# Pacing of the indirect scatters that dispatch token rows to expert slots in the MLP phase

A Trainium2 kernel in raw Bass, reviewed for correctness before it was run.

## The reference

~~~python
import numpy as np
import jax
import jax.numpy as jnp
def _softmax(x, axis=-1):
    return jax.nn.softmax(x, axis=axis)
def _gelu(x):
    return jax.nn.gelu(x, approximate=True)
def _silu(x):
    return jax.nn.silu(x)
def _sigmoid(x):
    return jax.nn.sigmoid(x)
def _layernorm(x, axis=-1, eps=1e-05):
    m = jnp.mean(x, axis=axis, keepdims=True)
    v = jnp.var(x, axis=axis, keepdims=True)
    return (x - m) / jnp.sqrt(v + eps)
def _scatter_add(tgt, idx, src, axis=0):
    return tgt.at[idx].add(src)
def _segment_sum(src, seg, n):
    return jax.ops.segment_sum(src, seg, n)
kernel_name = 'mk_prb_d2_jaxref_r4_73667d'
def setup_inputs(seed: int=0):
    np.random.seed(seed)
    _w = jnp.asarray
    def _L0_attn_setup():
        import jax, jax.numpy as jnp
        import numpy as np
        EMB, HEADS = (256, 16)
        S = EMB // HEADS
        key = jax.random.key(seed)
        ks = jax.random.split(key, 7)
        b, t = (2, 512)
        sc = 0.02
        return {'x': jax.random.normal(ks[0], (b, t, EMB), jnp.float32), 'W_down': jax.random.normal(ks[1], (EMB, EMB), jnp.float32) * sc, 'tokeys': jax.random.normal(ks[2], (HEADS, S, S), jnp.float32) * sc, 'toqueries': jax.random.normal(ks[3], (HEADS, S, S), jnp.float32) * sc, 'tovalues': jax.random.normal(ks[4], (HEADS, S, S), jnp.float32) * sc, 'W_unify': jax.random.normal(ks[5], (EMB, EMB), jnp.float32) * sc, 'b_unify': jax.random.normal(ks[6], (EMB,), jnp.float32) * sc}
    _L0_attn_in = _L0_attn_setup()
    def _L0_ffn_setup():
        import jax, jax.numpy as jnp
        import numpy as np
        N_EXPERTS = 16
        TOPK = 2
        CAPACITY_FACTOR = 1.0
        EPS_GATE = 1e-06
        LN_EPS = 1e-05
        key = jax.random.key(seed)
        ks = jax.random.split(key, 8)
        B, S, D, F, E = (4, 512, 256, 1024, N_EXPERTS)
        Fp = F // E
        s = 0.02
        return {'x': jax.random.normal(ks[0], (B, S, D), dtype=jnp.float32), 'wg': s * jax.random.normal(ks[1], (D, E), dtype=jnp.float32), 'bg': jnp.zeros((E,), dtype=jnp.float32), 'w1': s * jax.random.normal(ks[2], (E, D, Fp), dtype=jnp.float32), 'b1': jnp.zeros((E, Fp), dtype=jnp.float32), 'w2': s * jax.random.normal(ks[3], (E, Fp, D), dtype=jnp.float32), 'b2': jnp.zeros((E, D), dtype=jnp.float32), 'gamma': jnp.ones((D,), dtype=jnp.float32), 'beta': jnp.zeros((D,), dtype=jnp.float32)}
    _L0_ffn_in = _L0_ffn_setup()
    def _L1_attn_setup():
        import jax, jax.numpy as jnp
        import numpy as np
        from jax import lax
        B, T, D, H, K = (4, 512, 256, 1024, 3)
        EPS = 1e-06
        def _rmsnorm(z, w):
            return z * lax.rsqrt(jnp.mean(z * z, axis=-1, keepdims=True) + EPS) * w
        key = jax.random.key(seed)
        ks = jax.random.split(key, 12)
        return {'x': jax.random.normal(ks[0], (B, T, D), jnp.float32), 'norm_w': jnp.ones((D,), jnp.float32), 'conv_w': jax.random.normal(ks[1], (D, 1, K), jnp.float32) * 0.1, 'conv_b': jax.random.normal(ks[2], (D,), jnp.float32) * 0.01, 'a': jnp.tanh(jax.random.normal(ks[3], (D,), jnp.float32)), 'b': jax.random.normal(ks[4], (D,), jnp.float32), 'mlp_norm_w': jnp.ones((D,), jnp.float32), 'w_gate': jax.random.normal(ks[5], (D, H), jnp.float32) * D ** (-0.5), 'b_gate': jnp.zeros((H,), jnp.float32), 'w_up': jax.random.normal(ks[6], (D, H), jnp.float32) * D ** (-0.5), 'b_up': jnp.zeros((H,), jnp.float32), 'w_down': jax.random.normal(ks[7], (H, D), jnp.float32) * H ** (-0.5), 'b_down': jnp.zeros((D,), jnp.float32)}
    _L1_attn_in = _L1_attn_setup()
    def _L1_ffn_setup():
        import jax, jax.numpy as jnp
        import numpy as np
        B, T, C, E, K, CAP, H = (8, 512, 256, 8, 2, 1024, 1024)
        key = jax.random.key(seed)
        ks = jax.random.split(key, 6)
        s = 0.02
        return {'x': jax.random.normal(ks[0], (B, T, C), jnp.float32), 'rw1': s * jax.random.normal(ks[1], (C, H), jnp.float32), 'rb1': jnp.zeros((H,), jnp.float32), 'rw2': s * jax.random.normal(ks[2], (H, E), jnp.float32), 'rb2': jnp.zeros((E,), jnp.float32), 'ew1': s * jax.random.normal(ks[3], (E, C, H), jnp.float32), 'eb1': jnp.zeros((E, H), jnp.float32), 'ew2': s * jax.random.normal(ks[4], (E, H, C), jnp.float32), 'eb2': jnp.zeros((E, C), jnp.float32)}
    _L1_ffn_in = _L1_ffn_setup()
    _d = {'L0_attn_x': _L0_attn_in['x'], 'L0_attn_W_down': _L0_attn_in['W_down'], 'L0_attn_tokeys': _L0_attn_in['tokeys'], 'L0_attn_toqueries': _L0_attn_in['toqueries'], 'L0_attn_tovalues': _L0_attn_in['tovalues'], 'L0_attn_W_unify': _L0_attn_in['W_unify'], 'L0_attn_b_unify': _L0_attn_in['b_unify'], 'L0_ffn_wg': _L0_ffn_in['wg'], 'L0_ffn_bg': _L0_ffn_in['bg'], 'L0_ffn_w1': _L0_ffn_in['w1'], 'L0_ffn_b1': _L0_ffn_in['b1'], 'L0_ffn_w2': _L0_ffn_in['w2'], 'L0_ffn_b2': _L0_ffn_in['b2'], 'L0_ffn_gamma': _L0_ffn_in['gamma'], 'L0_ffn_beta': _L0_ffn_in['beta'], 'L1_attn_norm_w': _L1_attn_in['norm_w'], 'L1_attn_conv_w': _L1_attn_in['conv_w'], 'L1_attn_conv_b': _L1_attn_in['conv_b'], 'L1_attn_a': _L1_attn_in['a'], 'L1_attn_b': _L1_attn_in['b'], 'L1_attn_mlp_norm_w': _L1_attn_in['mlp_norm_w'], 'L1_attn_w_gate': _L1_attn_in['w_gate'], 'L1_attn_b_gate': _L1_attn_in['b_gate'], 'L1_attn_w_up': _L1_attn_in['w_up'], 'L1_attn_b_up': _L1_attn_in['b_up'], 'L1_attn_w_down': _L1_attn_in['w_down'], 'L1_attn_b_down': _L1_attn_in['b_down'], 'L1_ffn_rw1': _L1_ffn_in['rw1'], 'L1_ffn_rb1': _L1_ffn_in['rb1'], 'L1_ffn_rw2': _L1_ffn_in['rw2'], 'L1_ffn_rb2': _L1_ffn_in['rb2'], 'L1_ffn_ew1': _L1_ffn_in['ew1'], 'L1_ffn_eb1': _L1_ffn_in['eb1'], 'L1_ffn_ew2': _L1_ffn_in['ew2'], 'L1_ffn_eb2': _L1_ffn_in['eb2']}
    _x0 = _d['L0_attn_x']
    _d['L0_attn_x'] = jax.random.normal(jax.random.fold_in(jax.random.key(seed), 1), (1, 4096, 256), dtype=_x0.dtype)
    del _x0
    return _d
def reference(L0_attn_x, L0_attn_W_down, L0_attn_tokeys, L0_attn_toqueries, L0_attn_tovalues, L0_attn_W_unify, L0_attn_b_unify, L0_ffn_wg, L0_ffn_bg, L0_ffn_w1, L0_ffn_b1, L0_ffn_w2, L0_ffn_b2, L0_ffn_gamma, L0_ffn_beta, L1_attn_norm_w, L1_attn_conv_w, L1_attn_conv_b, L1_attn_a, L1_attn_b, L1_attn_mlp_norm_w, L1_attn_w_gate, L1_attn_b_gate, L1_attn_w_up, L1_attn_b_up, L1_attn_w_down, L1_attn_b_down, L1_ffn_rw1, L1_ffn_rb1, L1_ffn_rw2, L1_ffn_rb2, L1_ffn_ew1, L1_ffn_eb1, L1_ffn_ew2, L1_ffn_eb2):
    def _L0_attn_ref(x, W_down, tokeys, toqueries, tovalues, W_unify, b_unify):
        import jax, jax.numpy as jnp
        import numpy as np
        EMB, HEADS = (256, 16)
        S = EMB // HEADS
        b, t, e = x.shape
        h, s = (HEADS, S)
        scale = s ** (-0.25)
        xd = (x @ W_down).reshape(b, t, h, s)
        keys = jnp.einsum('bthk,hik->bthi', xd, tokeys) * scale
        queries = jnp.einsum('bthk,hik->bthi', xd, toqueries) * scale
        values = jnp.einsum('bthk,hik->bthi', xd, tovalues)
        dot = jnp.einsum('bqhs,bkhs->bhqk', queries, keys)
        attn = jax.nn.softmax(dot, axis=-1)
        out = jnp.einsum('bhqk,bkhs->bqhs', attn, values).reshape(b, t, e)
        return out @ W_unify + b_unify
    def _L0_ffn_ref(x, wg, bg, w1, b1, w2, b2, gamma, beta):
        import jax, jax.numpy as jnp
        import numpy as np
        N_EXPERTS = 16
        TOPK = 2
        CAPACITY_FACTOR = 1.0
        EPS_GATE = 1e-06
        LN_EPS = 1e-05
        B, S, D = x.shape
        E = wg.shape[1]
        capacity = int(CAPACITY_FACTOR * B)
        scores = jax.nn.softmax(x @ wg + bg, axis=-1)
        _, top_i = jax.lax.top_k(scores, TOPK)
        mask = jax.nn.one_hot(top_i, E, dtype=scores.dtype).sum(-2)
        masked = scores * mask
        denom = masked.sum(0, keepdims=True) + EPS_GATE
        route = masked / denom * capacity
        route_e = jnp.transpose(route, (2, 0, 1))
        max_len = S // 2
        _, seq_ids = jax.lax.top_k(route_e, max_len)
        seq_ids = jnp.sort(seq_ids, axis=-1)
        b_idx = jnp.arange(B)[None, :, None]
        xg = x[b_idx, seq_ids]
        h = jnp.einsum('ebld,edf->eblf', xg, w1) + b1[:, None, None, :]
        h = jax.nn.gelu(h, approximate=False)
        out = jnp.einsum('eblf,efd->ebld', h, w2) + b2[:, None, None, :]
        outs = jnp.zeros_like(x).at[b_idx, seq_ids].add(out)
        z = x + outs
        mu = z.mean(-1, keepdims=True)
        var = ((z - mu) ** 2).mean(-1, keepdims=True)
        return (z - mu) / jnp.sqrt(var + LN_EPS) * gamma + beta
    def _L1_attn_ref(x, norm_w, conv_w, conv_b, a, b, mlp_norm_w, w_gate, b_gate, w_up, b_up, w_down, b_down):
        import jax, jax.numpy as jnp
        import numpy as np
        from jax import lax
        B, T, D, H, K = (4, 512, 256, 1024, 3)
        EPS = 1e-06
        def _rmsnorm(z, w):
            return z * lax.rsqrt(jnp.mean(z * z, axis=-1, keepdims=True) + EPS) * w
        y = _rmsnorm(x, norm_w)
        y_conv = lax.conv_general_dilated(y.transpose(0, 2, 1), conv_w, window_strides=(1,), padding=[(K // 2, K // 2)], dimension_numbers=('NCH', 'OIH', 'NCH'), feature_group_count=D) + conv_b[None, :, None]
        y_conv = y_conv.transpose(0, 2, 1)
        s = jnp.tanh(a)
        by = b * y
        def step(h, by_t):
            h = s * h + by_t
            return (h, h)
        _, y_ssm = lax.scan(step, jnp.zeros((x.shape[0], x.shape[2]), x.dtype), by.transpose(1, 0, 2))
        y_ssm = y_ssm.transpose(1, 0, 2)
        x = x + y_conv + y_ssm
        z = _rmsnorm(x, mlp_norm_w)
        h = jax.nn.silu(z @ w_gate + b_gate) * (z @ w_up + b_up)
        return x + h @ w_down + b_down
    def _L1_ffn_ref(x, rw1, rb1, rw2, rb2, ew1, eb1, ew2, eb2):
        import jax, jax.numpy as jnp
        import numpy as np
        B, T, C, E, K, CAP, H = (8, 512, 256, 8, 2, 1024, 1024)
        Bx, Tx, Cx = x.shape
        N = Bx * Tx
        logits = jax.nn.relu(x @ rw1 + rb1) @ rw2 + rb2
        vals, ids = jax.lax.top_k(logits, K)
        probs = jax.nn.softmax(vals, axis=-1)
        ids_f = ids.reshape(N * K)
        probs_f = probs.reshape(N * K)
        xr = jnp.repeat(x.reshape(N, Cx), K, axis=0)
        m = jax.nn.one_hot(ids_f, E, dtype=jnp.int32)
        pos = jnp.cumsum(m, axis=0) - 1
        pos_tok = jnp.take_along_axis(pos, ids_f[:, None], axis=1)[:, 0]
        keep = (pos_tok < CAP).astype(x.dtype)
        pos_c = jnp.clip(pos_tok, 0, CAP - 1)
        disp = jnp.zeros((E, CAP, Cx), x.dtype).at[ids_f, pos_c].add(xr * keep[:, None])
        h = jax.nn.relu(jnp.einsum('enc,ech->enh', disp, ew1) + eb1[:, None, :])
        eo = jnp.einsum('enh,ehc->enc', h, ew2) + eb2[:, None, :]
        y = eo[ids_f, pos_c] * (probs_f * keep)[:, None]
        return y.reshape(Bx, Tx, K, Cx).sum(axis=2)
    x = L0_attn_x
    xn = _layernorm(x, axis=-1)
    x = x + _L0_attn_ref(xn, L0_attn_W_down, L0_attn_tokeys, L0_attn_toqueries, L0_attn_tovalues, L0_attn_W_unify, L0_attn_b_unify) + _L0_ffn_ref(xn, L0_ffn_wg, L0_ffn_bg, L0_ffn_w1, L0_ffn_b1, L0_ffn_w2, L0_ffn_b2, L0_ffn_gamma, L0_ffn_beta)
    xn = _layernorm(x, axis=-1)
    x = x + _L1_attn_ref(xn, L1_attn_norm_w, L1_attn_conv_w, L1_attn_conv_b, L1_attn_a, L1_attn_b, L1_attn_mlp_norm_w, L1_attn_w_gate, L1_attn_b_gate, L1_attn_w_up, L1_attn_b_up, L1_attn_w_down, L1_attn_b_down) + _L1_ffn_ref(xn, L1_ffn_rw1, L1_ffn_rb1, L1_ffn_rw2, L1_ffn_rb2, L1_ffn_ew1, L1_ffn_eb1, L1_ffn_ew2, L1_ffn_eb2)
    return x
_drawn_inputs = setup_inputs
def setup_inputs(seed=0):
    import zlib
    import numpy as np
    out = dict(_drawn_inputs(seed))
    spreads = {'L0_ffn_bg': (0.0, 0.1),
     'L0_ffn_b1': (0.0, 0.578),
     'L0_ffn_b2': (0.0, 0.1),
     'L0_ffn_gamma': (1.0, 0.2),
     'L0_ffn_beta': (0.0, 0.1),
     'L1_attn_norm_w': (1.0, 0.2),
     'L1_attn_mlp_norm_w': (1.0, 0.2),
     'L1_attn_b_gate': (0.0, 0.378),
     'L1_attn_b_up': (0.0, 0.416),
     'L1_attn_b_down': (0.0, 0.347),
     'L1_ffn_rb1': (0.0, 0.468),
     'L1_ffn_rb2': (0.0, 0.1),
     'L1_ffn_eb1': (0.0, 0.8),
     'L1_ffn_eb2': (0.0, 0.555)}
    factors = {'L0_attn_W_down': 8.0,
     'L0_attn_tokeys': 8.0,
     'L0_attn_toqueries': 8.0,
     'L0_attn_tovalues': 8.0,
     'L0_attn_W_unify': 8.0,
     'L0_attn_b_unify': 5.113,
     'L1_attn_conv_b': 8.0,
     'L1_ffn_rw1': 3.063,
     'L1_ffn_rw2': 2.759,
     'L1_ffn_ew1': 3.222}
    for name, (base, spread) in spreads.items():
        noise = np.random.default_rng([zlib.crc32(name.encode()), seed]).standard_normal(out[name].shape)
        drawn = base * np.exp(spread * noise) if base else spread * noise
        out[name] = jnp.asarray(drawn.astype(out[name].dtype))
    for name, factor in factors.items():
        out[name] = (out[name] * factor).astype(out[name].dtype)
    return out
~~~

## The kernel before

This version passed the check below.

Parts that the change does not touch are left out, as marked.

~~~python
from contextlib import ExitStack
import concourse.bass as bass
from concourse import mybir
F32 = mybir.dt.float32
F32R = mybir.dt.float32r
BF16 = mybir.dt.bfloat16
I32 = mybir.dt.int32
U32 = mybir.dt.uint32
ALU = mybir.AluOpType
ACT = mybir.ActivationFunctionType
AX = mybir.AxisListType
P = 128
T = 4096
C = 256
KC = C // P
NT = T // P
CH = 512
NCH = T // CH
TC = CH // P
HEADS = 16
D = C // HEADS
LN_EPS = 1e-5
# ... lines 23 to 26 left out
CAP = 1024
HID = 1024
MH = HID // P
IDENT, SUMCOL, DIAG8, BEFORE, ONES, RESET, IOTA, EXPAND, SUMPAIR = 0, 128, 145, 153, 281, 409, 921, 1433, 2457
SAME, EARLIER, TOKEN, CONSTS = 2491, 2619, 2747, 2779
ROW = C + 2
# ... lines 33 to 55 left out
class Phase:
# ... lines 57 to 62 left out
    def sb(self, name, shape, dt=F32):
        return self.stack.enter_context(self.nc.sbuf_tensor(f"{self.name}_{name}", shape, dt))
    def under(self, name, shape, dt=F32):
        with self.nc.sbuf_tensor(f"{self.name}_{name}", shape, dt) as tile:
            return tile
    def ps(self, name, shape=(P, CH), dt=F32):
        return self.stack.enter_context(self.nc.psum_tensor(f"{self.name}_{name}_sums", list(shape), dt))
    def sem(self, name):
        return self.stack.enter_context(self.nc.semaphore(f"{self.name}_{name}"))
# ... lines 72 to 80 left out
def front_phase(nc, x, w_down, head_weights, wg, bg, consts, CST, WD, BD, XN, XNT, SC, links):
    NB = 4
    with Phase(nc, "front") as ph:
        XS = [ph.sb(f"x_chunk{k}", [P, TC, C]) for k in range(NB)]
        WG = ph.sb("w_gate", [P, KC, E0])
        BG = ph.sb("b_gate", [P, E0])
        HW = ph.sb("head_weights", [P, 3, KC, D])
        BLK = ph.sb("block_diagonal", [P, 3 * KC, P])
        STATS = [ph.sb(f"stats{k}", [P, TC, 6]) for k in range(2)]
        MV = [ph.sb(f"mean_var{k}", [P, TC, 2]) for k in range(2)]
        VAR, STD, RSTD = ([ph.sb(f"{n}{k}", [P, TC]) for k in range(2)] for n in ("variance", "deviation", "rstd"))
        TP = [[ph.ps(f"transposed{k}_{m}") for m in range(KC)] for k in range(2)]
        GP = [ph.ps(f"gate{k}") for k in range(2)]
# ... lines 94 to 263 left out
def select_phase(nc, w1, w2, consts, CST, WD, BD, XNT, SC, MASKS, W1, W2, lead, q_scratch, k_scratch, v_scratch, links):
    BITS, MF = 30, F0 // P
    LOW = -2.0 ** 100
    NQK, EARLY, NBUF = 2 * KC * NCH, 6, 3
    with Phase(nc, "select") as ph:
        shape = [P, E0, NT]
        FIRST, SECOND, EQ, REST, ROUTE = (ph.sb(n, shape) for n in ("first", "second", "eq", "rest", "route"))
        BEST, PART, RECIP, HIGH = (ph.sb(n, [P, 2, NT]) for n in ("best", "part", "recip", "high"))
        LARGE = ph.sb("large", [P, 2, NT], I32)
        INDEX, TOK = (ph.sb(n, [P, NT]) for n in ("index", "token"))
        BYTOK = EQ[:, :, :].rearrange("p e t -> p (e t)").rearrange("p (j c) -> p j c", j=TC)
        BYEXP, GE, ORDER = (a[:, :, :].rearrange("p e t -> p (e t)") for a in (REST, ROUTE, FIRST))
        CUR, CAND, TAKE = (ph.sb(n, [P, 1], I32) for n in ("threshold", "candidate", "take"))
        COUNT, NEED = ph.sb("count", [P, 2]), ph.sb("need", [P, 1])
        GROUPS = ph.sb("groups", [P, 2 * P])
        WF = [ph.sb(f"w_whole{k}", [P, F0]) for k in range(4)]
        XD = [ph.sb(f"x_down_t{k}", [P, KC, CH]) for k in range(2)]
        HI, LO = ([tile[:, part * 4 * CH:(part + 1) * 4 * CH].rearrange("p (o t) -> p o t", t=CH)
# ... lines 282 to 284 left out
        VC = lead.VC
        XDP = [ph.ps(f"x_down{k}") for k in range(KC)]
        QKP = [ph.ps(f"queries_keys{k}") for k in range(2)]
        VP = [ph.ps(f"values{k}") for k in range(2)]
        TURN, TOTALS = ph.ps("turned"), ph.ps("totals")
# ... lines 290 to 299 left out
        PIECES = [[part[:, q, :] for part in W1] for q in range(KC)]
# ... lines 301 to 508 left out
def ffn0_phase(nc, x, b1, b2, gamma, beta, b_unify, consts, CST, MASKS, W1, W2, X, XNT, lead, q_scratch, k_scratch, v_scratch,
               max_scratch, links):
    MF, NS, NH = F0 // P, 4, 2
    U, ROWS48, ITEMS, FROM = 16, 3 * D, 48, 2
    with Phase(nc, "ffn0") as ph:
# ... lines 514 to 516 left out
        ROWS = ph.sb("gamma_beta_bias", [P, 3, C])
        EXP = ph.sb("expand", [P, MF, P], F32R)
        MB, MO = ([ph.sb(f"mask_{what}{k}", [P, CH], F32R) for k in range(2)] for what in ("bias", "ones"))
        XH, XL = ([ph.sb(f"xn_{part}{k}", [P, KC, CH], F32R) for k in range(2)] for part in ("high", "low"))
        G = [ph.sb(f"gelu{k}", [P, CH]) for k in range(2)]
        GH, GL = (ph.sb(f"gelu_{part}", [P, NS, CH], F32R) for part in ("high", "low"))
        Z = ph.sb("z", [P, TC, C])
        STATS, MV = ph.sb("stats", [P, TC, 6]), ph.sb("mean_var", [P, TC, 2])
        VAR, STD, RSTD = (ph.sb(n, [P, TC]) for n in ("variance", "deviation", "rstd"))
        LM = ph.sb("lead_max_parts", [P, 2, 6, 4, 2])
        NEG, ZERO = ph.sb("neg_max", [P, 2, 4]), ph.sb("zero", [P, 2, 4])
        MS = ph.sb("neg_max_split", [P, 2, 2, 4], F32R)
        HP = [ph.ps(f"hidden{k}") for k in range(NH)]
        SA = ph.ps("scores_q", [P, 2, CH])
        OP = [[ph.ps(f"out{k}_{h}") for h in range(2)] for k in range(2)]
# ... lines 532 to 544 left out
        BIASES = links.expect(1 + 1 + E0 // 2 + 3)
# ... lines 546 to 784 left out
def attention_phase(nc, q_scratch, k_scratch, v_scratch, max_scratch, den_scratch, recip_scratch, att_scratch, DISP, lead, outs,
                    w_unify, norm_w):
    U, NQ, NP = 16, T // CH, HEADS // 2
    HALF = 2 * NQ
    LEAD = U + 8
    RECIP_AT = 12
    NB, ROWS = 3, 3 * D
    FIRST, ROUND = 4, 4 * U
    TILES = HALF * ROUND
    with Phase(nc, "attention") as ph:
        sb, ps, sem = ph.sb, ph.ps, ph.sem
        QOP = [lead.Q, sb("q_operand1", [P, T], F32R)]
        KOP = [lead.K, sb("k_operand1", [P, T], F32R)]
        VH = [lead.VH, sb("v_heads1", [P, NT, 2, 32])]
        PR, DEN, RD = outs.PR, outs.DEN, outs.RD
        O4, OB = outs.O4, outs.OB
        MPART = [sb("max_parts0", [P, 2, 4, 4]), lead.MPART]
        NEG = sb("neg_max", [P, 2, 4])
        ZERO = sb("zero", [P, 2, 4])
        MS = [sb(f"neg_max_split{b}", [P, 2, 2, 4], F32R) for b in range(2)]
        EMPTY = sb("empty_rows", [P, 4, ROW])
        ST = [ps(f"scores_t{b}") for b in range(NB)]
        SA = [ps(f"scores_q{h}", [P, 2 * CH]) for h in range(2)]
        OP = ps("o_psum")
# ... lines 809 to 828 left out
        LOAD = 12 * 16
# ... lines 830 to 838 left out
        def _(sp):
            PARTS = [(h, n, part_q, part_k) for h in range(2) for n, (part_q, part_k) in enumerate(((1, 0), (0, 0), (0, 1)))]
# ... lines 841 to 1121 left out
def unify_phase(nc, consts, CST, att_scratch, den_scratch, recip_scratch, X, XN1, XT1, YT, outs, router, load_router, links):
    NP = HEADS // 2
    with Phase(nc, "unify") as ph:
        WU, NW, AT = outs.WU, outs.NW, outs.AT
        DEN, RD = ph.sb("last_denominators", [P, 32]), ph.sb("last_recip_den", [P, 32])
        YG = [ph.sb(f"y_chunk{k}", [P, TC, C]) for k in range(2)]
        STATS = ph.sb("stats", [P, TC, 6])
        MV = [ph.sb(f"mean_var{k}", [P, TC, 2]) for k in range(2)]
        SQ, ROOT, RECIP = ([ph.sb(f"{n}{k}", [P, 2, TC]) for k in range(2)] for n in ("variances", "roots", "recips"))
        UP = [[ph.ps(f"unified{k}_{h}") for h in range(2)] for k in range(2)]
        TP = [ph.ps(f"norm_transposed{k}") for k in range(2 * KC)]
# ... lines 1133 to 1136 left out
        EDGES, RECIPS = 2, 2
# ... lines 1138 to 1313 left out
def router_phase(nc, CST, XT1, YT, X2T, LG, router, links):
    with Phase(nc, "router") as ph:
        W1H, W1L = router.W1
        XH, XL = router.XN
        W2, B1, B2, CW, CB, AV, BV, RH = (router.W2, router.B1, router.B2, router.CW, router.CB, router.AV, router.BV,
                                          router.RH)
        S = AV
        L4 = RH[:, 3, :]
        HP = [ph.ps(f"hidden{k}") for k in range(3)]
        LP, SUM_P = ph.ps("logit_parts"), ph.ps("logits")
# ... lines 1324 to 1352 left out
                for m in range(MH):
                    pe.wait_ge(r_done, n * MH + m + 1 + (m < MH % 3))
                    for q in range(KC):
                        mm = products(nc, HP[m % 3][:, :], [w[:, q, m * P:(m + 1) * P] for w in (W1H, W1L)],
                                      [part[k][:, q, :] for part in (XH, XL)], q == 0, q == KC - 1)
                    mm.then_inc(h_ready, 1)
                    if m == 2 and not first:
                        sum_logits(n - 1)
                    if m == 5:
                        logits_unit(n, 0)
                logits_unit(n, 1)
            pe.wait_ge(w_split, 2)
            pe.wait_ge(router.w_in, router.w_total)
            body(0, 0, True)
            body(1, 1, False)
            with pe.Fori(0, NCH // 2 - 1) as i:
                for k in range(2):
                    body(2 * i + 2 + k, k, False)
            sum_logits(NCH - 1)
        @block.scalar
        def _(act):
            def copy_logits(n):
                act.wait_ge(s_ready, n + 1)
                nc.scalar.copy(LG[:, :, bass.ds(n * TC, TC)].rearrange("p e t -> p t e"),
                               SUM_P[:, 0:TC * E1].rearrange("p (t e) -> p t e", e=E1)).then_inc(l_copied, 1)
            def body(n, k, first):
                if not (isinstance(n, int) and n == NCH - 1):
                    router.high(nc, XT1, n + 1, 1 - k)
                for m in range(MH):
                    act.wait_ge(h_ready, n * MH + m + 1)
                    if m % 4 == 0 and not (first and m == 0):
                        act.wait_ge(l_unit, 2 * n + m // 4)
                    nc.scalar.activation(RH[:, m % 4, :], HP[m % 3][:, :], ACT.Relu, bias=B1[:, m:m + 1]).then_inc(r_done, 1)
                    if m == 4 and not first:
                        copy_logits(n - 1)
                act.wait_ge(l_unit, 2 * (n + 1))
                nc.scalar.copy(L4, LP[:, :]).then_inc(l4_copied, 1)
            act.sem_inc(r_done, 3)
            act.wait_ge(router.w_in, router.w_total)
            nc.scalar.activation(S[:, :], AV[:, :], ACT.Tanh).then_inc(decay_ready, 1)
            act.wait_ge(w_split, 2)
            body(0, 0, True)
            body(1, 1, False)
            with act.Fori(0, NCH // 2 - 2) as i:
                for k in range(2):
                    body(2 * i + 2 + k, k, False)
            for k in range(2):
                body(NCH - 2 + k, k, False)
            copy_logits(NCH - 1)
        @block.vector
        def _(dve):
            link = links.chain(dve)
            nc.vector.memset(LP[:, :], 0.0).then_inc(w_split, 1)
            dve.wait_ge(router.w_in, router.w_total)
            dve.wait_ge(decay_ready, 1)
            for k in range(KC):
                x2, y = X2T[:, k, :], YT[:, k, :]
                link(nc.vector.tensor_scalar(x2, y[:, 1:T + 1], BV[:, k:k + 1], None, ALU.mult))
                link(nc.vector.tensor_tensor_scan(x2, S[:, k:k + 1].to_broadcast([P, T]), x2, 0.0, ALU.mult, ALU.add))
                for w in range(3):
                    link(nc.vector.scalar_tensor_tensor(x2, y[:, w:w + T], CW[:, k, w:w + 1], x2, ALU.mult, ALU.add))
                link(nc.vector.scalar_tensor_tensor(x2, XT1[:, k, :], CB[:, k:k + 1], x2, ALU.add, ALU.add))
            dve.wait_ge(l_copied, NCH)
            link(nc.vector.tensor_tensor(LG[:, :, :], LG[:, :, :], B2[:, :].unsqueeze(2).to_broadcast([P, E1, NT]),
                                         ALU.add))
            links.close(link)
def dispatch_phase(nc, CST, LG, SLOTS, WEIGHTS, links):
    with Phase(nc, "dispatch") as ph:
        shape = [P, E1, NT]
        FIRST, SECOND, EQ, REST, MASK, RANK = (ph.sb(n, shape) for n in ("first", "second", "eq", "rest", "mask", "rank"))
        BEST1, BEST2, INDEX, POS, BASE, FULL, PROB = (ph.sb(n, [P, NT]) for n in
                                                      ("best1", "best2", "index", "pos", "base", "full", "prob"))
        ranks = Ranks(ph, E1)
        diff_ready, exp_ready = ph.sem("difference_ready"), ph.sem("exp_ready")
        block = ph.block()
        iota = CST[:, IOTA:IOTA + E1 * NT].rearrange("p (e t) -> p e t", t=NT)
        @block.scalar
        def _(act):
            act.wait_ge(diff_ready, 1)
            nc.scalar.activation(PROB[:, :], PROB[:, :], ACT.Exp).then_inc(exp_ready, 1)
        @block.tensor
        def _(pe):
            ranks.count(nc, pe, CST, MASK)
        @block.vector
        def _(dve):
            link = links.chain(dve)
            top_two(nc, link, CST, LG, E1, -3.0e38, (FIRST, SECOND, EQ, REST, BEST1, BEST2, INDEX))
            link(nc.vector.tensor_tensor(PROB[:, :], BEST2[:, :], BEST1[:, :], ALU.subtract))
            dve.sem_inc(diff_ready, 1)
            link(nc.vector.tensor_tensor(MASK[:, :, :], FIRST[:, :, :], SECOND[:, :, :], ALU.add))
            dve.sem_inc(ranks.mask_ready, 1)
            ranks.finish(nc, dve, link, CST, RANK)
            dve.wait_ge(exp_ready, 1)
            link(nc.vector.tensor_scalar(WEIGHTS[:, 0, :], PROB[:, :], 1.0, None, ALU.add))
            link(nc.vector.reciprocal(WEIGHTS[:, 0, :], WEIGHTS[:, 0, :]))
            link(nc.vector.tensor_tensor(WEIGHTS[:, 1, :], PROB[:, :], WEIGHTS[:, 0, :], ALU.mult))
            for k, hot in enumerate((FIRST, SECOND)):
                for dst, what in ((POS, RANK[:, :, :]), (BASE, iota)):
                    link(nc.vector.tensor_tensor(EQ[:, :, :], hot[:, :, :], what, ALU.mult))
                    link(nc.vector.tensor_reduce(dst[:, :], EQ[:, :, :].rearrange("p e t -> p t e"), AX.X, ALU.add))
                link(nc.vector.tensor_scalar(BASE[:, :], BASE[:, :], float(CAP), None, ALU.mult))
                link(nc.vector.tensor_scalar(FULL[:, :], POS[:, :], CAP - 0.5, float(1 << 20), ALU.is_ge, ALU.mult))
                link(nc.vector.tensor_tensor(INDEX[:, :], BASE[:, :], POS[:, :], ALU.add))
                link(nc.vector.tensor_tensor(INDEX[:, :], INDEX[:, :], FULL[:, :], ALU.add))
                link(nc.vector.tensor_copy(SLOTS[:, k, :], INDEX[:, :]))
            links.close(link)
def mlp_phase(nc, mlp_norm_w, w_gate, b_gate, w_up, b_up, w_down, b_down, CST, X2T, X, XN1, SLOTS, WEIGHTS, DISP,
              expert, ew1, eb1, eb2, links):
    with Phase(nc, "mlp") as ph:
        WH, WL, DH, DL = (ph.sb(n, s, F32R) for n, s in (("w_in_high", [P, 2 * KC, HID]), ("w_in_low", [P, 2 * KC, HID]),
                                                         ("w_down_high", [P, MH, C]), ("w_down_low", [P, MH, C])))
        BG, BU = ph.sb("b_gate", [P, MH]), ph.sb("b_up", [P, MH])
        BD = ph.sb("b_down", [P, C])
        NW = ph.sb("norm_w", [P, KC])
        EPS = ph.sb("eps", [P, 1])
        ONE = ph.sb("ones", [P, P], F32R)
        RMS = ph.sb("rms", [P, CH])
        ZF = ph.under("z", [P, KC, CH])
        SL = ph.sb("squares_low", [P, KC, CH], F32R)
        SH = ph.sb("squares_high", [P, KC, CH], F32R)
        S0, R0, B1, B2, (W1H, W1L) = expert.S1, expert.R[0], expert.B1[0], expert.B2[0], expert.W1[0]
        ZH, ZL = (ph.sb(f"z_{part}", [P, KC, CH], F32R) for part in ("high", "low"))
        GG = ph.sb("silu", [P, 2, CH])
        G = [GG[:, k, :] for k in range(2)]
        WS = ph.under("weights_whole", [P, 6, HID])
        HH, HL = ph.sb("hidden_high", [P, MH, CH], F32R), ph.sb("hidden_low", [P, MH, CH], F32R)
        WF = [WS[:, n, :] for n in range(6)]
        gate, up = (w.rearrange("(k p) n -> k p n", p=P) for w in (w_gate, w_up))
        down = w_down.rearrange("(m p) n -> p m n", p=P)
        PIECES = [(w[q].unsqueeze(1), WH[:, g * KC + q:g * KC + q + 1, :], WL[:, g * KC + q:g * KC + q + 1, :])
                  for g, w in enumerate((gate, up)) for q in range(KC)]
        PIECES += [(down[:, m:m + MH // 2, :], DH[:, m:m + MH // 2, :], DL[:, m:m + MH // 2, :]) for m in (0, MH // 2)]
        GP = [ph.ps(f"gate{k}") for k in range(2)]
        UP = [ph.ps(f"up{k}") for k in range(2)]
        OP = [ph.ps(f"out{k}") for k in range(2)]
        QP = ph.ps("squares")
        w_in = [ph.sem(f"weights_in{k}") for k in range(3)]
        b_in, BIASES = links.inputs, links.expect(4)
        w_split = ph.sem("weights_split")
        pool_set, sq_ready, sl_ready, sum_ready, rms_ready, z_ready = (
            ph.sem(n) for n in ("eps_then_weights_placed", "squares_ready", "squares_low_ready", "sums_ready", "rms_ready",
                                "z_ready"))
        g_ready, u_ready, s_done, h_done, h_split, o_ready, o_used = (ph.sem(n) for n in
                                                                      ("gate_ready", "up_ready", "silu_done",
                                                                       "hidden_done", "hidden_split", "out_ready",
                                                                       "out_used"))
        scattered = ph.sem("rows_written")
        block = ph.block()
        def chunks(engine, body):
            with engine.Fori(0, NCH - 1) as n:
                body(n, False)
            body(NCH - 1, True)
        @block.sync
        def _(sp):
            for dst, src in ((BG, b_gate), (BU, b_up)):
                sp.dma_start(dst[:, :], src.rearrange("(m p) -> p m", p=P), allow_slow_non_contiguous=True)\
                    .then_inc(b_in, 16)
            sp.dma_start(NW[:, :], mlp_norm_w.rearrange("(k p) -> p k", p=P), allow_slow_non_contiguous=True)\
                .then_inc(b_in, 16)
            sp.dma_start(BD[:, :], b_down.rearrange("(a n) -> a n", a=1).to_broadcast([P, C])).then_inc(b_in, 16)
            for n, (source, high, _) in enumerate(PIECES):
                sp.dma_start(WF[n].rearrange("p (a n) -> p a n", a=high.shape[1]), source).then_inc(w_in[n // 2], 16)
            sp.wait_ge(scattered, 2 * NT * 16)
            sp.dma_start(S0, ew1[0].rearrange("(k p) n -> p k n", p=P)).then_inc(expert.w1_in, 16)
            sp.dma_start(R0, DISP[0:CAP, :].rearrange("(n p) c -> p n c", p=P)).then_inc(expert.loaded[0], 16)
            sp.dma_start(B1[:, :], eb1[0].rearrange("(m p) -> p m", p=P), allow_slow_non_contiguous=True)\
                .then_inc(expert.loaded[0], 16)
            sp.dma_start(B2[:, :], eb2[0:1, :].to_broadcast([P, C])).then_inc(expert.loaded[0], 16)
        @block.gpsimd
        def _(pool):
            nc.gpsimd.memset(EPS[:, :], 1e-6).then_inc(pool_set, 1)
            for k in range(2):
                if k:
                    pool.wait_ge(scattered, NT * 16)
                nc.gpsimd.tensor_copy(XN1[:, :, C:C + 1], WEIGHTS[:, k, :].unsqueeze(2)).then_inc(pool_set, 1)
                pool.wait_ge(pool_set, k + 2)
                for t in range(NT):
                    pool.indirect_dma_start(DISP, bass.IndirectOffsetOnAxis(ap=SLOTS[:, k, t:t + 1], axis=0),
                                            XN1[:, t, :], None, bounds_check=E1 * CAP - 1, oob_is_err=False)\
                        .then_inc(scattered, 16)
            pool.wait_ge(scattered, 2 * NT * 16)
            pool.wait_ge(expert.w1_in, 16)
            nc.gpsimd.tensor_copy(W1H, S0).then_inc(pool_set, 1)
            pool.wait_ge(pool_set, 4)
            nc.gpsimd.tensor_tensor(W1L, S0, W1H.bitcast(F32), ALU.subtract).then_inc(expert.w1_split, 1)
        @block.tensor
        def _(pe):
            def sum_squares(n):
                pe.wait_ge(sl_ready, n + 1)
                for q in range(KC):
                    for part in (SL, SH):
                        mm = nc.tensor.matmul(QP[:, :], ONE[:, :], part[:, q, :], start=(q == 0 and part is SL),
                                              stop=(q == KC - 1 and part is SH))
                mm.then_inc(sum_ready, 1)
            def body(n, last):
                pe.wait_ge(z_ready, n + 1)
                for m in range(MH):
                    pe.wait_ge(h_done, n * MH + m + 1)
                    for g, (bank, ready) in enumerate(((GP, g_ready), (UP, u_ready))):
                        for q in range(KC):
                            w = [part[:, g * KC + q, m * P:(m + 1) * P] for part in (WH, WL)]
                            mm = products(nc, bank[m % 2][:, :], w, [part[:, q, :] for part in (ZH, ZL)],
                                          q == 0, q == KC - 1)
                        mm.then_inc(ready, 1)
                if not last:
                    sum_squares(n + 1)
                pe.wait_ge(o_used, n + 1)
                if n == 0:
                    pe.wait_ge(w_split, 1 + len(PIECES))
                for j in range(TC):
                    o = OP[j // 2][:, j % 2 * C:(j % 2 + 1) * C]
                    for m in range(MH):
                        if j == 0:
                            pe.wait_ge(h_split, n * MH + m + 1 + 2)
                        products(nc, o, [part[:, m, j * P:(j + 1) * P] for part in (HH, HL)],
                                 [part[:, m, :] for part in (DH, DL)], m == 0, m == MH - 1)
                    for q in range(KC):
                        mm = nc.tensor.matmul(o[:, q * P:(q + 1) * P], X2T[:, q, n * CH + j * P:n * CH + (j + 1) * P],
                                              CST[:, IDENT:IDENT + P], start=False, stop=True, skip_group_check=True)
                    mm.then_inc(o_ready, 1)
            pe.wait_ge(w_split, 1)
            sum_squares(0)
            pe.wait_ge(w_split, 1 + 4)
            for n in range(NCH):
                body(n, n == NCH - 1)
        @block.scalar
        def _(act):
            def squares(n):
                if not isinstance(n, int) or n:
                    act.wait_ge(sum_ready, n)
                nc.scalar.activation(SH[:, :, :], X2T[:, :, bass.ds(n * CH, CH)], ACT.Square).then_inc(sq_ready, 1)
            def roots(n):
                act.wait_ge(sum_ready, n + 1)
                nc.scalar.activation(RMS[:, :], QP[:, :], ACT.Sqrt, bias=EPS[:, :], scale=1.0 / C).then_inc(rms_ready, 1)
            def body(n, last):
                for m in range(MH):
                    act.wait_ge(g_ready, n * MH + m + 1)
                    act.wait_ge(h_split, n * MH + m + 1)
                    nc.scalar.activation(G[m % 2], GP[m % 2][:, :], ACT.Silu, bias=BG[:, m:m + 1])\
                        .then_inc(s_done, 1)
                    if m == 0 and not last:
                        squares(n + 1)
                if not last:
                    roots(n + 1)
            act.sem_inc(h_done, 2)
            act.sem_inc(h_split, 2)
            squares(0)
            act.wait_ge(pool_set, 1)
            roots(0)
            act.wait_ge(b_in, BIASES)
            chunks(act, body)
        @block.vector
        def _(dve):
            link = links.chain(dve)
            def low_squares(n):
                xs = X2T[:, :, bass.ds(n * CH, CH)]
                link(nc.vector.tensor_tensor(ZF[:, :, :], xs, xs, ALU.mult))
                dve.wait_ge(sq_ready, n + 1)
                link(nc.vector.tensor_tensor(SL[:, :, :], ZF[:, :, :], SH[:, :, :].bitcast(F32), ALU.subtract))
                dve.sem_inc(sl_ready, 1)
            def split_z(n):
                dve.wait_ge(rms_ready, n + 1)
                link(nc.vector.reciprocal(RMS[:, :], RMS[:, :]))
                for q in range(KC):
                    ins = nc.vector.scalar_tensor_tensor(ZF[:, q, :], X2T[:, q, bass.ds(n * CH, CH)], NW[:, q:q + 1],
                                                         RMS[:, :], ALU.mult, ALU.mult)
                link(ins)
                split(nc, link, ZF[:, :, :], ZH[:, :, :], ZL[:, :, :]).then_inc(z_ready, 1)
            def body(n, last):
                for m in range(MH):
                    dve.wait_ge(s_done, n * MH + m + 1)
                    dve.wait_ge(u_ready, n * MH + m + 1)
                    whole = G[m % 2]
                    nc.vector.scalar_tensor_tensor(whole, UP[m % 2][:, :], BU[:, m:m + 1], G[m % 2],
                                                   ALU.add, ALU.mult).then_inc(h_done, 1)
                    dve.wait_ge(h_done, n * MH + m + 3)
                    split(nc, link, whole, HH[:, m, :], HL[:, m, :]).then_inc(h_split, 1)
                    if m == 3 and not last:
                        low_squares(n + 1)
                if not last:
                    split_z(n + 1)
                for h in range(2):
                    dve.wait_ge(o_ready, n * TC + 2 * h + 2)
                    two = X[:, bass.ds(n * TC + 2 * h, 2), :]
                    ins = nc.vector.tensor_tensor(two, OP[h][:, :].rearrange("p (a c) -> p a c", a=2), two, ALU.add)
                link(ins)
                dve.sem_inc(o_used, 1)
                xs = X[:, bass.ds(n * TC, TC), :]
                link(nc.vector.tensor_tensor(xs, xs, BD[:, :].unsqueeze(1).to_broadcast([P, TC, C]), ALU.add))
            dve.sem_inc(o_used, 1)
            nc.vector.tensor_copy(ONE[:, :], CST[:, ONES:ONES + P]).then_inc(w_split, 1)
            low_squares(0)
            for n, (_, high, low) in enumerate(PIECES):
                if n % 2 == 0:
                    dve.wait_ge(w_in[n // 2], 32)
                whole = WF[n].rearrange("p (a n) -> p a n", a=high.shape[1])
                split(nc, link, whole, high, low).then_inc(w_split, 1)
                if n == 1:
                    dve.wait_ge(b_in, BIASES)
                    split_z(0)
            first, per_chunk = link.base + link.n, MH + 2 + 3 + 2
            with dve.Fori(0, NCH - 1) as n:
                link.start(first + n * per_chunk)
                body(n, False)
            link.start(first + (NCH - 1) * per_chunk)
            body(NCH - 1, True)
            links.close(link)
class Lead:
    def __init__(self, sb, under):
        self.Q, self.K = sb("q_operand0", [P, T], F32R), sb("k_operand0", [P, T], F32R)
        self.ONE, self.MPART = sb("ones_rows", [2, CH], F32R), sb("max_parts1", [P, 2, 4, 4])
        with ExitStack() as values:
            self.VC = [under(f"value_chunk{k}", [P, HEADS // 2, TC // 2, 2, 32], values) for k in range(2)]
        self.VH = sb("v_heads0", [P, NT, 2, 32])
class FirstExpert:
    def __init__(self, sb, sem):
        self.R = [sb("first_expert_rows", [P, CAP // P, ROW])[:, :, :]]
        self.W1 = [[sb(f"first_expert_w1_{part}", [P, KC, HID], F32R)[:, :, :] for part in ("high", "low")]]
        self.S1 = sb("w1_whole", [P, KC, HID])[:, :, :]
        self.B1, self.B2 = [sb("first_expert_b1", [P, MH])], [sb("first_expert_b2", [P, C])]
        self.w1_in, self.w1_split = sem("w1_in"), sem("w1_split")
        self.loaded = [sem(f"expert_in{k}") for k in range(2)]
def expert_phase(nc, ew1, eb1, ew2, eb2, CST, expert, DISP, X, out, links):
    NS = CAP // P
    with Phase(nc, "experts") as ph:
        S1, S2 = expert.S1, ph.sb("w2_whole", [P, MH, C])
        W1 = expert.W1 + [[ph.sb(f"w1_{part}1", [P, KC, HID], F32R) for part in ("high", "low")]]
        W2 = [[ph.sb(f"w2_{part}{k}", [P, MH, C], F32R) for part in ("high", "low")] for k in range(2)]
        B1 = expert.B1 + [ph.sb("b1_1", [P, MH])]
        B2 = expert.B2 + [ph.sb("b2_1", [P, C])]
        R = expert.R + [ph.sb("rows1", [P, NS, ROW])[:, :, :]]
        O = [ph.sb(f"out{k}", [P, TC, C]) for k in range(2)]
        HF = [ph.sb(f"hidden{k}", [P, CH]) for k in range(2)]
        RT = [ph.sb(f"rows_t_{part}", [P, KC, CH], F32R) for part in ("high", "low")]
        HH, HL = (ph.sb(f"hidden_{part}", [P, MH, CH], F32R) for part in ("high", "low"))
        TP = [ph.ps(f"transposed{k}") for k in range(KC)]
        HP = [ph.ps(f"hidden{k}") for k in range(2)]
        OP = [ph.ps(f"out{k}") for k in range(2)]
        s1_in, w1_split, loaded = expert.w1_in, expert.w1_split, expert.loaded
        s2_in, w2_split = (ph.sem(n) for n in ("w2_in", "w2_split"))
        added = [ph.sem(f"out_rows_added{k}") for k in range(2)]
        weighted, filled = ph.sem("out_weighted"), ph.sem("out_filled")
        t_ready, rth_ready, rt_ready, h_ready, r_done, h_split, o_ready, o_copied = (
            ph.sem(n) for n in ("transposed_ready", "rows_high_ready", "rows_low_ready", "hidden_ready", "relu_done",
                                "hidden_split", "out_ready", "out_copied"))
        block = ph.block()
        LOAD, ADDED = 3 * 16, TC * 16
        def experts(engine, body):
            for k in range(2):
                body(k, 0, k, k == 0, False)
            with engine.Fori(1, E1 // 2 - 1) as i:
                for k in range(2):
                    body(2 * i + k, i, k, False, False)
            for k in range(2):
                body(E1 - 2 + k, E1 // 2 - 1, k, False, k == 1)
# ... lines 1708 to 1873 left out
def build(nc, ins, out):
    with ExitStack() as whole:
        def sb(name, shape, dt=F32, stack=whole, side="left"):
            return stack.enter_context(nc.sbuf_tensor(name, shape, dt, side=side))
        def sem(name):
            return whole.enter_context(nc.semaphore(name))
        links = Links(sem("vector_chain"), sem("parameters_in"))
        q_scratch = nc.dram_tensor("q_scratch", (2, C, T), F32).ap()
        k_scratch = nc.dram_tensor("k_scratch", (2, C, T), F32).ap()
        v_scratch = nc.dram_tensor("v_scratch", (HEADS // 2, P, NT, 2 * 32), F32).ap()
        max_scratch = nc.dram_tensor("max_scratch", (2, P, 16), F32).ap()
        att_scratch = nc.dram_tensor("attention_scratch", (2 * D + C, T), F32).ap()
        recip_scratch = nc.dram_tensor("recip_scratch", (2 * D + C, T), F32).ap()
        den_scratch = nc.dram_tensor("denominator_scratch", (2 + HEADS, T), F32).ap()
        DISP = nc.dram_tensor("expert_rows", (E1 * CAP, ROW), F32).ap()
        L0, L1 = (lambda name: ins["L0_" + name]), (lambda name: ins["L1_" + name])
        CST = sb("constants", [P, EXPAND])
        X = sb("residual", [P, NT, C])
# ... lines 1892 to 1894 left out
        with ExitStack() as stack:
            XNT = sb("xn_t", [P, KC, T], stack=stack)
            MASKS = [sb(f"expert_mask_{what}", [P, CH], stack=stack) for what in ("ones", "bias")]
# ... lines 1898 to 1900 left out
            SC = sb("gate_scores", [P, E0, NT], stack=scores)
            WD = sb("w_down", [P, KC, C], stack=scores)
            BD = sb("block_diagonal_t", [P, 3 * KC, P], stack=scores)
# ... lines 1904 to 1912 left out
        SLOTS = sb("slots", [P, 2, NT], I32)
        WEIGHTS = sb("expert_weights", [P, 2, NT])
        with ExitStack() as left:
            with ExitStack() as right, ExitStack() as top:
# ... lines 1917 to 1924 left out
                V = sb("values", [P, NT * ROW], stack=values)
# ... lines 1926 to 1928 left out
                LG = sb("router_logits", [P, E1, NT], stack=left)
                router.parameters(lambda name, shape: sb(name, shape, stack=left), sem, links)
                YT = sb("y_t", [P, KC, T + 2], stack=top)
# ... lines 1932 to 1966 left out
def kernel(**inputs):
# ... lines 1968 to 1974 left out
    ins = {name[3:]: nc.dram_tensor(name, a.shape, mybir.dt.from_np(a.dtype), kind="ExternalInput").ap()
           for name, a in arrays.items()}
    out = nc.dram_tensor("out_0", (1, T, C), F32, kind="ExternalOutput").ap()
# ... lines 1978 to 1981 left out
~~~

## The change

The Pool engine issues 64 indirect scatters, 32 token tiles for each of two choices, which copy rows of `XN1` into the expert row buffer `DISP`. The new version limits how many are outstanding. From the third scatter on, Pool waits on `scattered` so that all but one of the earlier scatters are counted complete before the next is issued. This keeps the software descriptor queue shallow while one transfer still overlaps the issue of the next.

~~~diff
--- before.py
+++ after.py
@@ -1526,8 +1526,10 @@
                     pool.wait_ge(scattered, NT * 16)
                 nc.gpsimd.tensor_copy(XN1[:, :, C:C + 1], WEIGHTS[:, k, :].unsqueeze(2)).then_inc(pool_set, 1)
                 pool.wait_ge(pool_set, k + 2)
                 for t in range(NT):
+                    if k * NT + t >= 2:
+                        pool.wait_ge(scattered, (k * NT + t - 1) * 16)
                     pool.indirect_dma_start(DISP, bass.IndirectOffsetOnAxis(ap=SLOTS[:, k, t:t + 1], axis=0),
                                             XN1[:, t, :], None, bounds_check=E1 * CAP - 1, oob_is_err=False)\
                         .then_inc(scattered, 16)
             pool.wait_ge(scattered, 2 * NT * 16)
~~~

## The check

The check is the build for the chip, then a run in the instruction-level simulator with its race detector on. The run must end, and the outputs must be finite and agree with the reference within bounds. The ways it can end:

A. it passes
B. a data race: two accesses to the same memory (SBUF, PSUM or DRAM) that nothing orders, a PSUM bank conflict among them
C. a semaphore race: a wait that different increments can meet, or an increment or clear that is not ordered with a wait and can change what the wait sees
D. deadlock or hang: instructions wait on each other for ever, whether the build finds the cycle, the simulator stops, or the run times out
E. NaN or inf turns up in an output or on the way
F. wrong values: finite, but they differ from the reference by more than the check allows
G. a read of memory that was never written or still holds another tile's data, or an access out of bounds
H. the build refuses the kernel: no space, an operand or instruction that the hardware rules do not allow, or a check of the builder such as low-precision accumulation
I. the chip stops the program with an error

## The review, before the run

**What changed.** Only the Pool block of `mlp_phase` differs. Let i = `k * NT + t`, from 0 to 63. From i = 2, Pool runs `pool.wait_ge(scattered, (k * NT + t - 1) * 16)` before it issues scatter i.

**Counts and liveness.** Each scatter adds 16. Before scatter i, i scatters have been issued, so 16·i will arrive, and the wait asks for 16·(i − 1). The last new wait, at i = 63, asks for 992 of 1008. No wait depends on a later instruction of its own engine, so there is no deadlock. At i = 32 the wait asks for 496, after `pool.wait_ge(scattered, NT * 16)` has already seen 512. At i = 33 it asks for 512, also met. The final waits on Pool and SP still ask for 2·32·16 = 1024, the full total.

**Which increments satisfy a new wait.** This place deserves the least trust. At i = 2, scatters 0 and 1 are both issued with nothing between them, both add 16 to `scattered`, and the wait is for 16. Scatter 0 can meet it, scatter 1 can meet it, or parts of both can.

The same holds at i = 3. The wait for 32 has 0, 1 and 2 issued (48 possible), and any two of them suffice. An earlier ambiguous wait has proved neither 0 nor 1 complete, so the ambiguity carries on through the first half. The drain to 512 at k = 1 clears it, and it returns at i = 34, where the wait for 528 has 32 and 33 in flight.

The Trainium skill's page "DMA: Bandwidth & Descriptors" says that a DMA's 16 counts come from engines that finish independently. Two DMAs in flight on one semaphore can therefore satisfy a partial wait before the older one has landed. It also says that sharing a queue does not order completions. A shared Pool queue therefore does not close this suspicion.

The old code had no such wait. Both `NT * 16` and `2 * NT * 16` equal everything issued so far, so only the complete set could meet them. The weight loads of this phase follow that rule. `w_in` has three semaphores, each waited on at 32 after exactly two loads. `loaded` and `added` have one semaphore per buffer.

**Does data depend on the ambiguous waits?** No. `XN1[:, t, :]` and `SLOTS[:, k, t:t + 1]` are not rewritten between scatters. The only rewrite is the weight column at k = 1, behind the full 512. SP reads `DISP` after 1024. A wrong guess about which scatter finished would corrupt nothing, so wrong values or a data race are unlikely. The semaphore ambiguity exists regardless.

**Checked and found safe.**
- `pool_set`: EPS gives 1, the two weight copies give 2 and 3, and the W1H copy gives 4. The waits of `k + 2` and 4 match.
- `DISP` destinations: slot index is expert·CAP + rank. Overflow adds 1 << 20, and `bounds_check` drops it. This is unchanged.
- `scattered` is incremented only by the scatters and waited on only by Pool and SP.
- The first-expert loads on SP and the W1 split on Pool still follow the full 1024.
- PSUM banks, SBUF allocation, shapes, dtypes and numerics are untouched.
- The build sees only more `wait_ge` instructions with constant values, so nothing new is there to refuse.

**What could still let it pass.** The race detector might treat Pool DMAs of one queue as completing in issue order, or might ignore a wait that guards no data. No line of the kernel supports either.

Chances: A 22%, B 3%, C 71%, D 1%, E 0.5%, F 1%, G 0.5%, H 0.5%, I 0.5%.

Forecast: C

## The result

The version failed with a semaphore race.

~~~text
SemaphoreRace: Pool (I-32379) waits for semaphore $240 mlp_rows_written >= 16, which can be met by Pool (I-32373) (incremented it to 16) and also by Pool (I-32376) (incremented it to 32): on hardware the wait may pass after either.
~~~

## The repair

A later version passed the same check. Against the failing version:

~~~diff
--- before.py
+++ after.py
@@ -1521,20 +1521,20 @@
         @block.gpsimd
         def _(pool):
             nc.gpsimd.memset(EPS[:, :], 1e-6).then_inc(pool_set, 1)
             for k in range(2):
                 if k:
                     pool.wait_ge(scattered, NT * 16)
                 nc.gpsimd.tensor_copy(XN1[:, :, C:C + 1], WEIGHTS[:, k, :].unsqueeze(2)).then_inc(pool_set, 1)
                 pool.wait_ge(pool_set, k + 2)
                 for t in range(NT):
-                    if k * NT + t >= 2:
-                        pool.wait_ge(scattered, (k * NT + t - 1) * 16)
+                    if t % 2 == 0 and k + t:
+                        pool.wait_ge(scattered, (k * NT + t) * 16)
                     pool.indirect_dma_start(DISP, bass.IndirectOffsetOnAxis(ap=SLOTS[:, k, t:t + 1], axis=0),
                                             XN1[:, t, :], None, bounds_check=E1 * CAP - 1, oob_is_err=False)\
                         .then_inc(scattered, 16)
             pool.wait_ge(scattered, 2 * NT * 16)
             pool.wait_ge(expert.w1_in, 16)
             nc.gpsimd.tensor_copy(W1H, S0).then_inc(pool_set, 1)
             pool.wait_ge(pool_set, 4)
             nc.gpsimd.tensor_tensor(W1L, S0, W1H.bitcast(F32), ALU.subtract).then_inc(expert.w1_split, 1)
         @block.tensor
~~~

## Why

**The fault.** Two added lines cause it. They are `if k * NT + t >= 2:` and `pool.wait_ge(scattered, (k * NT + t - 1) * 16)`, placed before an indirect scatter that ends in `.then_inc(scattered, 16)`.

Number the scatters i = `k * NT + t`. Before scatter i, exactly i scatters have been issued, so 16·i is the most that `scattered` can reach. The new wait asks for 16·(i − 1), one scatter short of that. The line is written as though the count came in issue order, so that 16·(i − 1) would mean scatters 0 to i − 2 had finished. A shared counter does not record whose increment arrived.

**How the message arises.** The semaphore `mlp_rows_written` is `scattered`, made by `ph.sem("rows_written")`. A wait for 16 occurs only where (i − 1)·16 = 16, so the wait reported at I-32379 is the one in front of scatter i = 2. Only scatters 0 and 1 have been issued by then, and nothing else increments this semaphore. The two Pool instructions in the message, I-32373 and I-32376, are therefore those two scatters. In the simulated run one brought the count to 16 and the other to 32. Nothing between them fixes that order, so either could supply the 16.

By the same arithmetic the waits at i = 3 to 31 and i = 34 to 63 are ambiguous too, though the message names only the first. The waits at i = 32 and 33 ask for 496 and 512. `pool.wait_ge(scattered, NT * 16)` at the start of k = 1 has already seen 512 by then, so both are met in advance.

The earlier version had no wait below the issued total. It waited for 512 with 32 scatters issued and for 1024 with 64, and only the whole set can meet those.

**The repair.** One changed line removes the fault: `pool.wait_ge(scattered, (k * NT + t) * 16)`. It asks for 16·i, which is everything issued so far. Every outstanding increment must arrive, so no other combination can satisfy it.

The `t % 2 == 0` part places the wait before every second scatter. It sets how many may be in flight and has nothing to do with the race. The `k + t` part only drops a wait for 0 at i = 0. At i = 32 the new wait repeats the 512 that was already waited for, which is harmless.

This is a cure, not a silencing. After each new wait no scatter is in flight, and at most two scatters are outstanding at any time. The price is a full drain after each pair, so the rolling overlap that the failing version aimed at is gone.

A rolling depth of two could use one semaphore for even and one for odd scatters, each waited on at the full count issued to it, with the later waits in Pool and SP changed to match (not run).

**Not settled.** No timing is shown, so the cost of the drains and the value of pacing at all are open. Whether the checker would report anything after the first race in the failing version is also not shown.

## On a chip

The ambiguity is real on a chip: the Trainium skill's page "DMA: Bandwidth & Descriptors" says that two DMAs in flight on one semaphore can fill a partial wait before the older one has landed, so the limit on outstanding scatters would not mean what it says. By the code shown no wrong data should follow, because the rewrite of the `XN1` weight column waits for the full 512 and the load of `DISP` in this phase waits for the full 1024. No chip run is shown.

## The review in hindsight

The review forecast C and named the very wait that the tool reported. The deciding step was the count at i = 2: "scatters 0 and 1 are both issued with nothing between them, both add 16 to `scattered`, and the wait is for 16."

It then compared this with the old waits, which "equal everything issued so far". That is the property the repair restores. It also refused to let the shared Pool queue stand in for completion order, and it kept the question of data apart from the question of the semaphore. That is why it did not drift to a data race or wrong values.

The remaining doubts, that the detector might treat Pool DMAs of one queue as completing in issue order or might ignore a wait guarding no data, could not be closed from the code. The result closes both for this case: the checker objected to this wait.

## What to carry to other kernels

When a change adds throttling waits on a semaphore that several DMAs in flight share, compare each wait value with the total issued before it. A value below that total does not say which DMA finished, even when all come from one queue, unless an earlier wait has already seen the count reach it. Wait for the full issued total, or give each in-flight slot its own semaphore and wait on it at the full count issued to it. In this case the checker reported the ambiguity although no data depended on the wait.
